# A change to a kernel

A Trainium2 kernel in raw Bass. Each change is traced through the code before it is run; then its result is given, and at the end why.

## The inputs

From the reference program:

~~~python
kernel_name = 'mk_sandwich_d1_jaxref_r4_667b44'
~~~

The reference program's inputs, by name, type and shape:

~~~text
L0_attn_x: float32 [2, 2048, 256]
L0_attn_Wq: float32 [1024, 256]
L0_attn_Wk: float32 [1024, 256]
L0_attn_Wv: float32 [1024, 256]
L0_attn_Wa: float32 [1024, 256]
L0_attn_ba: float32 [1024]
L0_attn_Wb: float32 [16, 256]
L0_attn_bb: float32 [16]
L0_attn_Wg: float32 [16, 256]
L0_attn_bg: float32 [16]
L0_attn_WaR: float32 [1024, 256]
L0_attn_baR: float32 [1024]
L0_attn_Wo: float32 [256, 1024]
L0_attn_ln_w: float32 [256]
L0_attn_ln_b: float32 [256]
L0_ffn_router_w: float32 [64, 256]
L0_ffn_e_bias: float32 [64]
L0_ffn_Wg: float32 [64, 256, 128]
L0_ffn_Wu: float32 [64, 256, 128]
L0_ffn_Wd: float32 [64, 128, 256]
L0_ffn_SWg: float32 [256, 256]
L0_ffn_SWu: float32 [256, 256]
L0_ffn_SWd: float32 [256, 256]
~~~

## The kernel

This version passes the check below. Parts that the changes do not touch are left out, as marked.

~~~python
import collections
from contextlib import ExitStack
import concourse.bass as bass
from concourse import mybir
ALU = mybir.AluOpType
ACT = mybir.ActivationFunctionType
F32 = mybir.dt.float32
AX_X = mybir.AxisListType.X
P = 128
C = 64
NB = 6
NW = 2
Q = 32
EPS = 1e-5
K_TINY = 1e-24
STREAMS = [(0, 0), (0, 1), (1, 0), (1, 1)]
# ... lines 17 to 28 left out
SMALL = {"V": "act", "KT": "act", "A": "dve", "PQ": "dve", "RQ": "dve", "Z": "act", "X": "act",
         "KS": "dve", "KR": "act", "U": "act", "PR": "dve", "W": "act", "O": "out", "SU": "dve", "RU": "dve",
# ... lines 31 to 33 left out
def order_of_jobs(n, chunks):
# ... lines 35 to 37 left out
    ends = [("A", f"{g}{h}") for g, h in STREAMS] * front
    if n < 0:
        return ends + two("V")
    jobs = [("XT", "")] * front + two("KS") + two("a") * front + two("KR") + two("r") * front + [("BG", "")] * front
    jobs += [("RT", "")] + [("PQ", str(i)) for i in range(4)] + two("k") * front + [("RL", "")] + two("RQ")
    jobs += [("KT", f"{g}{h}") for g in range(2) for h in range(2)] + two("q") * front + [("SG", "")]
    jobs += two("Z") + two("X") + two("U") + two("PR") + two("SU") + two("NS") * front + two("O") + [("SD", "")]
    jobs += two("W") + two("RU") + ends + [("RK", "")] * route + [("OUT", "")] + two("V") * front
    return jobs
class Order:
    def __init__(self, chunks):
        self.chunks = chunks
        self.engine, self.emptied, self.done, self.before = {}, {}, {}, {}
        for table, banks in ((SMALL, NB), (WIDE, NW)):
# ... lines 52 to 54 left out
            for p, (n, kind, name) in enumerate(mine):
                seen[table[kind]] += 1
                signalled += kind != "O"
                self.engine[n, name] = ("" if table is SMALL else "front_", table[kind])
                self.done[n, name] = (p, signalled)
                self.before[n, name] = (mine[p - banks][0], mine[p - banks][2]) if p >= banks else None
                self.emptied[n, name] = seen[table[kind]]
    def bank(self, t, n, name):
        p = self.done[n, name][0]
        return t.ps[p % NB] if self.engine[n, name][0] == "" else t.ps[NB + p % NW]
# ... lines 65 to 76 left out
def wait_done(eng, t, o, n, name):
    eng.wait_ge(t.sem["front_mm" if o.engine[n, name][0] else "mm_done"], o.done[n, name][1])
def wait_emptied(eng, t, o, n, name):
    front, engine = o.engine[n, name]
    if engine == "out":
        eng.wait_ge(t.sem["out_emptied"], o.emptied[n, name])
    else:
        eng.wait_ge(t.sem["front_" + engine if front else engine + "_emptied"], o.emptied[n, name])
# ... lines 85 to 89 left out
def alloc_shared(nc, ctx):
# ... lines 91 to 94 left out
    t.ps = [ctx.enter_context(nc.psum_tensor(f"bank{i}", [P, 512], F32)) for i in range(8)]
    names = ["consts_loaded", "x_loaded", "x_res_loaded",
             "mm_done", "front_mm", "dve_emptied", "act_emptied", "out_emptied", "front_dve", "front_act",
# ... lines 98 to 100 left out
             "N_ready", "T_ready", "inv_s_ready", "inv_r_ready", "B_ready", "BR_ready", "O_begun", "O_done",
# ... lines 102 to 110 left out
    t.sem, t.sems = semaphores(nc, ctx, names)
# ... lines 112 to 139 left out
def alloc_attention(nc, ctx, t):
# ... lines 141 to 144 left out
    t.wo = sb("wo", [P, 8, 256])
    t.wbg = sb("wbg", [P, 2, 2, 16])
    t.gate_bias = sb("gate_bias", [P, 2, 8])
    t.bg_bias = sb("bg_bias", [P, 2, 16])
# ... lines 149 to 154 left out
    t.ones_pair = sb("ones_pair", [P, P])
    t.blank = sb("blank", [P, ROW])
    t.S, t.R = sb("S", [P, 16, C]), sb("R", [P, 16, C])
# ... lines 158 to 166 left out
    t.kplus_both = sb("kplus", [P, 2, 1024])
    t.kplus = [t.kplus_both[:, g, :].rearrange("p (u n) -> p u n", n=C) for g in range(2)]
    t.kminus = [t.c[:, 0, :, :], t.c[:, 1, :, :]]
    t.pq = sb("pq", [P, 2, 16, C])
    t.rqplus = sb("rqplus", [P, 16, C])
    t.V, t.KRt = sb("V", [P, 16, C]), sb("KRt", [P, 16, C])
    t.bgz = sb("bgz", [P, 2, 16])
    t.beta = [sb(f"beta{i}", [P, 2, 16]) for i in range(2)]
    t.L = [sb("L_s", [P, 16, C]), sb("L_r", [P, 16, C])]
    t.T, t.N, t.Z = (sb(n, [P, 32, Q]) for n in ("T", "N", "Z"))
    t.D = t.T
    t.tri, t.step = sb("tri", [P, Q, Q]), sb("step", [P, 256])
    t.inv = [sb("inv_s", [P, 16, C]), sb("inv_r", [P, 16, C])]
    t.pqT = sb("pqT", [P, 16, 2, C])
    t.rqT = sb("rqT", [P, 16, C])
    t.kT = [sb("kT_s", [P, 16, C]), sb("kT_r", [P, 16, C])]
    t.B, t.U = sb("B", [P, 16, C]), sb("U", [P, 16, C])
    t.BR = sb("BR", [P, 16, C])
# ... lines 185 to 199 left out
    t.sum0, t.sum1, t.row = ring("sum0_"), ring("sum1_"), ring("row")
    t.eps = ctx.enter_context(nc.sbuf_tensor("eps", [P, 1], F32))
    t.fin_stats = ctx.enter_context(nc.sbuf_tensor("fin_stats", [P, 4, 6], F32))
    t.fin_mv = ctx.enter_context(nc.sbuf_tensor("fin_mv", [P, 2, 4, 2], F32))
    t.fin_tmp = ctx.enter_context(nc.sbuf_tensor("fin_tmp", [P, 2, 2, 4], F32))
def bc(ap, n):
    p, u = ap.shape
    return ap.rearrange("p (u o) -> p u o", o=1).broadcast_to([p, u, n])
def over(ap, u):
    p, n = ap.shape
# ... lines 210 to 215 stand in the diff
    link(nc.vector.tensor_tensor(t.sfc[:], t.score[:], t.e_bias[:], ALU.add))
    for g in range(G):
        last = nc.vector.max(t.top[:, g, :], t.sfc[:, 8 * g:8 * g + 8])
    link(last)
    link(nc.vector.tensor_tensor(t.gsum[:], t.top[:, :, 0], t.top[:, :, 1], ALU.add))
def route_groups(nc, t, link):
    link(nc.vector.max(t.gtop[:], t.gsum[:]))
    link(nc.vector.memset(t.gtop[:, 4:8], BIG))
    link(nc.vector.match_replace(out=t.grep[:], in_to_replace=t.gtop[:], in_values=t.gsum[:], imm_value=-BIG))
    link(nc.vector.tensor_scalar(t.gmask[:], t.grep[:], -BIG, None, ALU.is_equal))
    link(nc.vector.tensor_tensor(t.sfc[:].rearrange("p (g e) -> p g e", e=8),
                                 t.sfc[:].rearrange("p (g e) -> p g e", e=8), bc(t.gmask[:], 8), ALU.mult))
# ... lines 228 to 238 left out
    before, after = t.pages[(n + 1) % 2], t.pages[n % 2]
# ... lines 240 to 259 left out
        ins = nc.vector.scalar_tensor_tensor(out=t.page_seen[:, i, :], in0=t.pages[n % 2][:], scalar=t.tile_of[:, i:i + 1],
                                             in1=t.page_seen[:, i, :], op0=ALU.is_le, op1=ALU.add)
# ... lines 262 to 267 left out
def scatter_row(nc, t, table, row, k):
    nc.gpsimd.indirect_dma_start(
        out=table, out_offset=bass.IndirectOffsetOnAxis(ap=t.place8_i[:, k:k + 1], axis=0),
# ... lines 271 to 281 left out
def shared_up(nc, t, ps):
    for w, at in ((t.shg, 0), (t.shu, 256)):
        for half in range(2):
            for kt in range(2):
                mm = nc.tensor.matmul(ps[:, at + P * half:at + P * half + P], w[:, kt, P * half:P * half + P],
                                      t.xfs[:, kt, :], start=(kt == 0), stop=(kt == 1))
    return mm
def shared_down(nc, t, ps):
    for half in range(2):
        mm = nc.tensor.matmul(ps[:, 0:256], t.sh_h[:, P * half:P * half + P], t.shd[:, half, :],
                              start=(half == 0), stop=(half == 1))
# ... lines 293 to 298 left out
def invert_steps(nc, t, link, begin, end):
    s = t.tri
    for k in range(begin, end):
        rest = Q - 1 - k
# ... lines 303 to 308 left out
        else:
            step = t.step[:, 0:k * rest].rearrange("p (c i) -> p c i", i=rest)
            link(nc.vector.tensor_tensor(step, s[:, 0:k, k:k + 1].broadcast_to([P, k, rest]), over(s[:, k, k + 1:Q], k), ALU.mult))
            link(nc.vector.tensor_tensor(s[:, 0:k, k + 1:Q], s[:, 0:k, k + 1:Q], step, ALU.add))
def norm_matmul(nc, t, ps, i):
    squares = t.tri[:].rearrange("p c i -> p (c i)")
    for m in range(2):
        mm = nc.tensor.matmul(ps[:, 256 * m:256 * m + 256], t.ones_pair[:, :],
                              squares[:, 512 * i + 256 * m:512 * i + 256 * m + 256], start=True, stop=True)
    return mm
def key_norms(nc, t, link, sums):
    link(nc.scalar.activation(sums, sums, ACT.Ln, bias=t.tiny[:, 1:2]))
    nc.scalar.activation(sums, sums, ACT.Exp, scale=-0.5).then_inc(t.sem["norm_ready"], 1)
# ... lines 322 to 333 stand in the diff
    return nc.scalar.activation(t.bgz[:].rearrange("p g u -> p (g u)"), ps[:, 0:32], ACT.Exp, scale=-1.0)
def row_coefficients(nc, t, beta):
    for g, h in STREAMS:
        half = slice(8 * h, 8 * h + 8)
        nc.gpsimd.tensor_tensor(t.L[g][:, half, :], bc(beta[:, g, half], C), over(t.neg_strict[:], 8),
                                ALU.mult).then_inc(t.sem["coef_ready"], 1)
def attention(nc, t, chunks, X, d):
    o = Order(chunks)
    with nc.Block() as block:
        half = [slice(8 * h, 8 * h + 8) for h in range(2)]
# ... lines 344 to 346 left out
        def _(sp):
            def blank_pages(n, begin, end):
                for i in range(begin, end):
                    sp.dma_start(d.table[P * i + 1:P * i + P + 1, :], t.blank[:, :]).then_inc(
                        t.sem[f"blank{n % 3}_stored"], 16)
            for n in range(chunks):
                front, route, ahead = flags(n)
                first = blank_before(n)
                sp.dma_start(d.acc1[P * n:P * n + P, :], t.blank[:, 0:256]).then_inc(t.sem["zero_stored"], 16)
                blank_pages(n, first, (3 * first + blank_before(n + 1)) // 4)
# ... lines 357 to 365 left out
                blank_pages(n, (3 * first + blank_before(n + 1)) // 4, (first + blank_before(n + 1)) // 2)
                sp.wait_ge(t.sem["N_ready"], n + 1)
                blank_pages(n, (first + blank_before(n + 1)) // 2, blank_before(n + 1))
# ... lines 369 to 373 left out
            for n in range(chunks - 3, chunks):
                wait_blank(sp, t, n)
            sp.wait_ge(t.sem["zero_stored"], 16 * (chunks + 1))
            sp.wait_ge(t.sem["x_res_loaded"], 32 * chunks)
            sp.wait_ge(t.sem["x2_stored"], 32 * chunks)
            sp.wait_ge(t.sem["sh_stored"], 32 * chunks)
        @block.tensor
        def _(pe):
            def begin(n, name):
# ... lines 383 to 397 stand in the diff
                        for j in range(2):
                            r = slice(C * j, C * j + C)
                            mm = nc.tensor.matmul(ps[r, C * i:C * i + C], lhsT(r, u), rhs(r, u),
                                                  start=(m == 0), stop=(m == len(pairs) - 1))
                return mm
            def units(n, name, h, pairs):
                products(begin(n, name), h, pairs).then_inc(t.sem["mm_done"], 1)
            def of(x):
                return lambda r, u: x[r, u, :]
            def projection(n, name, w, i):
                ps = begin(n, name)
                for m in range(4):
                    for kt in range(2):
                        hp = 4 * i + m
                        mm = nc.tensor.matmul(ps[:, P * m:P * m + P], w[:, kt, P * hp:P * hp + P],
                                              t.xnT[:, kt, :], start=(kt == 0), stop=(kt == 1))
# ... lines 414 to 428 stand in the diff
                                                      start=(kt == 0), stop=(kt == 1))
                    mm.then_inc(t.sem["mm_done"], 1)
            triangles(-1)
            values(-1)
            for n in range(chunks):
                front, route, ahead = flags(n)
                if front:
                    ps = begin(n, "XT")
                    need(pe, t, "xhat_ready", o.base("xhat_ready", n))
                    for kt in range(2):
# ... lines 439 to 453 stand in the diff
                    ps = begin(n, "BG")
                    gate_matmuls(nc, t, ps).then_inc(t.sem["front_mm"], 1)
                ps = begin(n, "RT")
                pe.wait_ge(t.sem["xf_ready"], n + 1)
                for kt in range(2):
                    mm = nc.tensor.transpose(ps[:, P * kt:P * kt + P], t.xrow[n % 2][:, P * kt:P * kt + P], t.ident[:, :])
                mm.then_inc(t.sem["front_mm"], 1)
                need(pe, t, "queries_made", o.base("queries_made", n))
                for i in range(4):
                    ps = begin(n, f"PQ{i}")
                    for m in range(4):
                        u = 4 * i + m
                        for j in range(2):
                            r = slice(C * j, C * j + C)
                            mm = nc.tensor.matmul(ps[r, 2 * C * m:2 * C * m + 2 * C], t.kminus[0][r, u, :],
                                                  t.pq[r, :, u, :], start=True, stop=True)
                    mm.then_inc(t.sem["mm_done"], 1)
# ... lines 471 to 473 left out
                ps = begin(n, "RL")
# ... lines 475 to 478 left out
                for h in range(2):
                    units(n, f"RQ{h}", h, [(of(t.kminus[1]), of(t.rqplus))])
                for g in range(2):
                    for h in range(2):
                        units(n, f"KT{g}{h}", h, [(of(t.kminus[g]), lambda r, u: t.eye[r, :])])
# ... lines 484 to 486 left out
                ps = begin(n, "SG")
                shared_up(nc, t, ps).then_inc(t.sem["front_mm"], 1)
                pe.wait_ge(t.sem["N_ready"], n + 1)
                for g in range(2):
                    ps = begin(n, f"Z{g}")
                    for u in range(16):
                        for j in range(2):
                            top, low = slice(C * j, C * j + Q), slice(C * j + Q, C * j + C)
                            mm = nc.tensor.matmul(ps[top, Q * u:Q * u + Q], t.L[g][low, u, 0:Q], t.N[low, 16 * g + u, :],
                                                  start=True, stop=True)
                    mm.then_inc(t.sem["mm_done"], 1)
                pe.wait_ge(t.sem["T_ready"], n + 1)
                for g in range(2):
                    wait_emptied(pe, t, o, n, f"Z{g}")
                    ps = begin(n, f"X{g}")
                    for u in range(16):
                        for j in range(2):
                            top = slice(C * j, C * j + Q)
                            mm = nc.tensor.matmul(ps[top, Q * u:Q * u + Q], t.T[top, 16 * g + u, :],
                                                  t.Z[top, 16 * g + u, :], start=True, stop=True)
                    mm.then_inc(t.sem["mm_done"], 1)
# ... lines 508 to 519 stand in the diff
                    pe.wait_ge(t.sem["keys_squared"], n + 1)
# ... lines 521 to 542 stand in the diff
                    triangles(n)
                if route:
                    ps = begin(n, "RK")
                    pe.wait_ge(t.sem["sel_ready"], o.base("sel_ready", n + 1))
                    rank_matmuls(nc, t, ps).then_inc(t.sem["front_mm"], 1)
                ps = begin(n, "OUT")
                for h in range(2):
                    wait_emptied(pe, t, o, n, f"O{h}")
                for hp in range(8):
                    both = t.V[:, 2 * hp:2 * hp + 2, :].rearrange("p b n -> p (b n)")
                    mm = nc.tensor.matmul(ps[:, 0:256], both, t.wo[:, hp, :], start=(hp == 0), stop=(hp == 7))
                mm.then_inc(t.sem["mm_done"], 1)
# ... lines 555 to 557 left out
        def _(dve):
# ... lines 559 to 563 left out
            def mm(n, name):
                wait_done(dve, t, o, n, name)
                return o.bank(t, n, name)
            def ln_stats(i, src):
                link(nc.vector.bn_stats(t.stats[:, i, :], src))
                nc.vector.bn_aggr(t.mv[:, i, :], t.stats[:, i, :]).then_inc(t.sem["ln_var_ready"], 1)
            def ln_apply(i, order, dst, src):
                dve.wait_ge(t.sem["ln_guess_ready"], order)
                dve.wait_ge(t.sem["ln_var_ready"], order)
                return nc.vector.tensor_scalar(dst, src, t.mv[:, i, 0:1], t.ln_tmp[:, i, 1:2],
                                               ALU.subtract, ALU.mult)
            def masked(n):
# ... lines 576 to 582 stand in the diff
                nc.vector.tensor_tensor_scan(t.c[:, gate, :, :].rearrange("p u n -> p (u n)"), t.restart[:],
                                             t.z[:, gate, :], 0.0, ALU.mult, ALU.add).then_inc(t.sem["scan_done"], 1)
            masked(-1)
            for n in range(chunks):
                front, route, ahead = flags(n)
                norms = o.base("ln_var_ready", n)
                dve.wait_ge(t.sem["act_diag"], 2 * n + 2)
                dve.wait_ge(t.sem["pool_diag"], 2 * n + 2)
                link(nc.vector.transpose(t.tri[:], t.D[:].rearrange("p n c -> p c n")))
                ln_stats(2, t.y[:, :])
# ... lines 593 to 596 left out
                nc.vector.tensor_tensor(t.y[:], t.x_res[:], t.y[:], ALU.add).then_inc(t.sem["x2_made"], 1)
                dve.wait_ge(t.sem["x2_made"], n + 1)
                ln_stats(3, t.y[:, :])
                if ahead:
                    dve.wait_ge(t.sem["x_loaded"], 32 * n + 32)
                    ln_stats(0, t.x_new[:, :])
                invert_steps(nc, t, link, 7, 11)
                if n >= 2:
                    wait_done(dve, t, o, n - 2, "RT")
                ln_apply(3, norms + 2, t.xrow[n % 2][:, 0:256], t.y[:, :]).then_inc(t.sem["xf_ready"], 1)
# ... lines 607 to 613 stand in the diff
                if ahead:
                    res = t.res[(n + 2) % 3]
                    ln_apply(0, norms + 3, res[:, :], t.x_new[:, :]).then_inc(t.sem["res_ready"], 1)
                    dve.wait_ge(t.sem["res_ready"], n + 1)
                    ln_stats(1, res[:, :])
                invert_steps(nc, t, link, 11, 15)
                for i in range(4):
                    ps = mm(n, f"PQ{i}")
                    nc.vector.tensor_tensor(t.pqT[:, 4 * i:4 * i + 4, :, :].rearrange("p u g n -> p u (g n)"),
# ... lines 623 to 625 left out
                if front:
                    wait_emptied(dve, t, o, n, "BG")
                    beta = t.beta[(n + 1) % 2]
                    link(nc.vector.tensor_scalar(beta[:], t.bgz[:], 1.0, None, ALU.add))
                    nc.vector.reciprocal(beta[:], beta[:]).then_inc(t.sem["beta_ready"], 1)
# ... lines 631 to 634 left out
                for h in range(2):
                    ps = mm(n, f"RQ{h}")
                    nc.vector.tensor_tensor(t.rqT[:, half[h], :], blk(ps[:, :]), over(t.pq_mask[:, 1, :], 8),
# ... lines 638 to 641 left out
                nc.vector.transpose(t.T[:].rearrange("p n c -> p c n"), t.tri[:]).then_inc(t.sem["T_ready"], 1)
                if front:
                    wait_done(dve, t, o, n, "KT11")
                    running_sum(n, 0)
                    running_sum(n, 1)
                dve.wait_ge(t.sem["sh_sig_ready"], n + 1)
                shared_hidden_on_vector(nc, t, link, mm(n, "SG")).then_inc(t.sem["front_dve"], 1)
                if route:
                    wait_emptied(dve, t, o, n, "RL")
                    route_scores(nc, t, link)
# ... lines 652 to 666 stand in the diff
                if front:
                    keys = t.k[:].rearrange("p u n -> p (u n)")
                    dve.wait_ge(t.sem["norm_ready"], n + 1)
                    link(nc.vector.tensor_tensor(keys, keys, t.tri[:].rearrange("p c i -> p (c i)"), ALU.mult))
                    dve.wait_ge(t.sem["dec_ready"], 2 * n + 2)
                    c2 = t.c[:].rearrange("p g u n -> p g (u n)")
                    nc.vector.tensor_tensor(c2, over(keys, 2), c2, ALU.mult)
                    nc.vector.tensor_tensor(t.kplus_both[:], over(keys, 2), t.z[:], ALU.mult).then_inc(t.sem["plus_made"], 1)
                    nc.vector.tensor_tensor(t.pq[:, 0, :, 1:C], t.k[:, :, 1:C], t.dec[:, 0, :, 0:C - 1], ALU.mult)
                    nc.vector.tensor_copy(t.pq[:, 0, :, 0:1], t.k[:, :, 0:1])
                dve.wait_ge(t.sem["O_begun"], n + 1)
                for h in range(2):
                    ps = mm(n, f"SU{h}")
                    nc.vector.tensor_tensor(t.S[:, half[h], :], blk(ps[:, :]), t.S[:, half[h], :],
                                            ALU.add).then_inc(t.sem["dve_emptied"], 1)
                wait_emptied(dve, t, o, n, "SU1")
                nc.vector.tensor_tensor(t.S[:], t.S[:], bc(t.dec_end[n % 2][:, 0, :], C),
                                        ALU.mult).then_inc(t.sem["states_ready"], 1)
                if front:
                    wait_emptied(dve, t, o, n, "q1")
                    nc.vector.tensor_tensor(t.pq[:, 1, :, :], t.q[:], t.dec[:, 0, :, :], ALU.mult)
                    nc.vector.tensor_tensor(t.rqplus[:], t.q[:], t.dec[:, 1, :, :], ALU.mult)
                    nc.vector.tensor_copy(t.dec_end[(n + 1) % 2][:], t.dec[:, :, :, C - 1]).then_inc(t.sem["queries_made"], 1)
                for h in range(2):
                    ps = mm(n, f"RU{h}")
                    nc.vector.tensor_tensor(t.R[:, half[h], :], blk(ps[:, :]), t.R[:, half[h], :],
                                            ALU.add).then_inc(t.sem["dve_emptied"], 1)
                wait_emptied(dve, t, o, n, "RU1")
                nc.vector.tensor_tensor(t.R[:], t.R[:], bc(t.dec_end[n % 2][:, 1, :], C),
# ... lines 696 to 711 left out
        def _(act):
# ... lines 713 to 717 left out
            def mm(n, name):
                wait_done(act, t, o, n, name)
                return o.bank(t, n, name)
            def empty(n, name, dst):
                ps = mm(n, name)
                nc.scalar.copy(dst, blk(ps[:, :])).then_inc(t.sem["act_emptied"], 1)
            def front_copy(n, name, dst):
                ps = mm(n, name)
                nc.scalar.copy(dst, blk(ps[:, :])).then_inc(t.sem["front_act"], 1)
# ... lines 727 to 731 left out
            def diagonal(n, g):
                wait_emptied(act, t, o, n, f"A{g}1")
                for q in (0, 2):
                    r = slice(Q * q, Q * q + Q)
                    ins = nc.scalar.copy(t.D[r, 16 * g:16 * g + 16, :], t.L[g][r, :, 0:Q])
# ... lines 737 to 752 left out
            def empty_values(n):
                for h in range(2):
                    empty(n, f"V{h}", t.V[:, half[h], :])
# ... lines 756 to 758 left out
            for n in range(chunks):
# ... lines 760 to 763 left out
                if front:
                    ps = mm(n, "XT")
                    for kt in range(2):
                        ins = nc.scalar.activation(t.xnT[:, kt, :], ps[:, P * kt:P * kt + P], ACT.Identity,
                                                   bias=t.lnb[:, kt:kt + 1], scale=t.lnw[:, kt:kt + 1])
                    ins.then_inc(t.sem["front_act"], 1)
                ln_guess(3, norms + 2)
                if ahead:
                    ln_guess(0, norms + 3)
# ... lines 773 to 779 stand in the diff
                    gate_exp(nc, t, mm(n, "BG")).then_inc(t.sem["front_act"], 1)
                    log_gate(n, 0)
                ps = mm(n, "RT")
                nc.scalar.copy(t.xfs[:], ps[:, 0:2 * P].rearrange("p (k n) -> p k n", n=P)).then_inc(t.sem["front_act"], 1)
                if ahead:
                    ln_guess(1, norms + 4)
                if front:
                    front_copy(n, "k0", t.k[:, half[0], :])
                    front_copy(n, "k1", t.k[:, half[1], :])
# ... lines 789 to 791 left out
                for g in range(2):
                    for h in range(2):
                        empty(n, f"KT{g}{h}", t.kT[g][:, half[h], :])
                if front:
                    front_copy(n, "q0", t.q[:, half[0], :])
                    front_copy(n, "q1", t.q[:, half[1], :])
# ... lines 798 to 801 left out
                def inverse_diagonal(q):
                    r = slice(Q * q, Q * q + Q)
                    return nc.scalar.copy(t.inv[0][r, :, Q * (q % 2):Q * (q % 2) + Q], t.N[r, 0:16, :])
                inverse_diagonal(0)
                inverse_diagonal(1)
                for g in range(2):
                    ps = mm(n, f"Z{g}")
                    for j in range(2):
                        r = slice(C * j, C * j + Q)
                        ins = nc.scalar.copy(t.Z[r, 16 * g:16 * g + 16, :], ps[r, :].rearrange("p (u n) -> p u n", n=Q))
# ... lines 812 to 814 left out
                for g in range(2):
                    ps = mm(n, f"X{g}")
                    for j in range(2):
                        r = slice(C * j, C * j + Q)
                        ins = nc.scalar.copy(t.inv[g][r, :, Q:2 * Q], ps[r, :].rearrange("p (u n) -> p u n", n=Q))
                    ins.then_inc(t.sem["act_emptied"], 1)
                if front:
                    tri = t.tri[:].rearrange("p c i -> p (c i)")
                    act.wait_ge(t.sem["T_ready"], n + 1)
                    wait_emptied(act, t, o, n, "k1")
# ... lines 825 to 831 stand in the diff
                    for i in range(2):
                        ps = mm(n, f"NS{i}")
                        nc.scalar.activation(tri[:, 512 * i:512 * i + 512], ps[:, :], ACT.Relu,
                                             bias=t.tiny[:, 0:1]).then_inc(t.sem["front_act"], 1)
                    wait_emptied(act, t, o, n, "NS1")
                    key_norms(nc, t, link, tri)
                ps = mm(n, "SD")
                need(act, t, "sh_stored", 32 * n)
                nc.scalar.copy(t.sh_y[:], ps[:, 0:256]).then_inc(t.sem["front_act"], 1)
# ... lines 841 to 850 stand in the diff
                    empty_values(n)
        @block.gpsimd
        def _(pool):
            def diagonal(n):
                for g in range(2):
                    wait_emptied(pool, t, o, n, f"A{g}1")
                    for q in (1, 3):
                        r = slice(Q * q, Q * q + Q)
                        ins = nc.gpsimd.tensor_copy(t.D[r, 16 * g:16 * g + 16, :], t.L[g][r, :, Q:2 * Q])
# ... lines 860 to 862 left out
            for n in range(chunks):
# ... lines 864 to 878 left out
                for q in range(4):
                    r = slice(Q * q, Q * q + Q)
                    ins = nc.gpsimd.tensor_copy(t.inv[1][r, :, Q * (q % 2):Q * (q % 2) + Q], t.N[r, 16:32, :])
                ins.then_inc(t.sem["inv_r_ready"], 1)
                pool.wait_ge(t.sem["inv_r_ready"], n + 1)
                if front:
                    wait_done(pool, t, o, n, "Z1")
                    pool.wait_ge(t.sem["beta_ready"], n + 1)
                    row_coefficients(nc, t, t.beta[(n + 1) % 2])
                if n >= 2:
                    pool.wait_ge(t.sem["BR_ready"], 2 * n + 1)
                    scatter_row(nc, t, d.table, t.xrow[(n - 1) % 2], 5)
                    pool.wait_ge(t.sem["BR_ready"], 2 * n + 2)
                    scatter_row(nc, t, d.table, t.xrow[(n - 1) % 2], 6)
                    pool.wait_ge(t.sem["O_begun"], n + 1)
# ... lines 894 to 897 left out
def first_front(nc, t, X, d, consts, late):
    with nc.Block() as block:
        half = [slice(8 * h, 8 * h + 8) for h in range(2)]
        @block.sync
        def _(sp):
# ... lines 903 to 906 left out
            for dst, src in consts:
                sp.dma_start(dst, src).then_inc(t.sem["consts_loaded"], 16)
            for dst, src in late:
                sp.dma_start(dst, src).then_inc(t.sem["late_loaded"], 16)
# ... lines 911 to 914 left out
        def _(pool):
# ... lines 916 to 922 left out
            nc.gpsimd.memset(t.S[:], 0.0)
# ... lines 924 to 931 left out
            nc.gpsimd.memset(t.R[:], 0.0)
            nc.gpsimd.memset(t.y[:], 0.0)
            nc.gpsimd.memset(t.x_res[:], 0.0)
            nc.gpsimd.memset(t.inv[0][:], 0.0)
            nc.gpsimd.memset(t.inv[1][:], 0.0)
# ... lines 937 to 941 left out
            row_coefficients(nc, t, t.beta[0])
            pool.wait_ge(t.sem["key_ready"], 1)
            for g in range(2):
                pool.wait_ge(t.sem["dec_ready"], g + 1)
                nc.gpsimd.tensor_tensor(t.kminus[g][:], t.k[:], t.c[:, g, :, :], ALU.mult)
                nc.gpsimd.tensor_tensor(t.kplus[g][:], t.k[:], t.dec[:, g, :, :], ALU.mult)
            nc.gpsimd.tensor_copy(t.pq[:, 0, :, 0:1], t.k[:, :, 0:1])
            nc.gpsimd.tensor_tensor(t.pq[:, 0, :, 1:C], t.k[:, :, 1:C], t.dec[:, 0, :, 0:C - 1], ALU.mult)
            pool.wait_ge(t.sem["front_act"], 3)
            nc.gpsimd.tensor_tensor(t.pq[:, 1, :, :], t.q[:], t.dec[:, 0, :, :], ALU.mult)
            nc.gpsimd.tensor_tensor(t.rqplus[:], t.q[:], t.dec[:, 1, :, :], ALU.mult)
        @block.vector
        def _(dve):
# ... lines 955 to 961 left out
            for i, (src, dst) in enumerate(((t.x_new, t.res[0]), (t.res[0], t.xhat), (t.xrow[1], t.res[1]), (t.res[1], t.xhat))):
# ... lines 963 to 968 left out
                ins = nc.vector.tensor_scalar(dst[:, :], src[:, 0:256], t.mv[:, i, 0:1], t.ln_tmp[:, i, 1:2],
# ... lines 970 to 976 left out
            for gate in range(2):
                for i in range(2):
                    dve.wait_ge(t.sem["front_mm"], 1 + 2 * gate + i + 1)
                    nc.vector.tensor_tensor(
                        t.z[:, gate, 512 * i:512 * i + 512].rearrange("p (m n) -> p m n", n=P),
                        t.ps[2 * gate + i][:, :].rearrange("p (m n) -> p m n", n=P),
                        bc(t.gate_bias[:, gate, 4 * i:4 * i + 4], P), ALU.add).then_inc(t.sem["front_dve"], 1)
# ... lines 984 to 990 left out
            link(nc.vector.tensor_scalar(t.beta[0][:], t.bgz[:], 1.0, None, ALU.add))
            nc.vector.reciprocal(t.beta[0][:], t.beta[0][:]).then_inc(t.sem["beta_ready"], 1)
# ... lines 993 to 998 left out
        def _(pe):
# ... lines 1000 to 1005 left out
            for f, w in enumerate((t.wa, t.war, t.wk)):
# ... lines 1007 to 1027 left out
        def _(act):
# ... lines 1029 to 1053 left out
            for h in range(2):
                act.wait_ge(t.sem["front_mm"], 5 + h + 1)
                ins = nc.scalar.copy(t.k[:, half[h], :], blk(t.ps[4 + h][:, :]))
            ins.then_inc(t.sem["front_act"], 1)
            for h in range(2):
                act.wait_ge(t.sem["front_mm"], 7 + h + 1)
                ins = nc.scalar.copy(t.q[:, half[h], :], blk(t.ps[6 + h][:, :]))
# ... lines 1061 to 1074 left out
def last_tile(nc, t, d, chunks):
    before, row = t.xrow[(chunks - 1) % 2], t.xrow[chunks % 2]
    with nc.Block() as block:
# ... lines 1078 to 1082 left out
        def _(dve):
# ... lines 1084 to 1088 left out
            def layernorm(i, order, dst, src):
# ... lines 1090 to 1093 left out
                return nc.vector.tensor_scalar(dst, src, t.mv[:, i, 0:1], t.ln_tmp[:, i, 1:2], ALU.subtract, ALU.mult)
# ... lines 1095 to 1115 left out
        def _(act):
# ... lines 1117 to 1130 left out
            nc.scalar.copy(t.xfs[:], t.ps[0][:, 0:2 * P].rearrange("p (k n) -> p k n", n=P)).then_inc(
# ... lines 1132 to 1141 left out
            nc.scalar.copy(t.sh_y[:], t.ps[5][:, 0:256]).then_inc(t.sem["sh_ready"], 1)
# ... lines 1143 to 1172 left out
def experts(nc, t, d):
    T_bank, gu_bank, hT_bank, y_bank = (0, 1), (2, 3, 4), 5, (6, 7)
    with nc.Block() as block:
# ... lines 1176 to 1183 left out
        def _(pool):
            for i in range(TILES):
# ... lines 1186 to 1188 left out
                nc.gpsimd.indirect_dma_start(
                    out=(d.acc0, d.acc1)[i % 2],
                    out_offset=bass.IndirectOffsetOnAxis(ap=t.to_row[i % 8][:, 0:1], axis=0),
# ... lines 1192 to 1195 left out
        def _(pe):
            expert = {}
            def transpose(i):
                pe.wait_ge(t.sem[f"row_loaded{i % X_RING}"], 16 * (i // X_RING + 1))
                if i >= 2:
                    pe.wait_ge(t.sem["xT_ready"], i - 1)
                for kt in range(2):
                    mm = nc.tensor.transpose(t.ps[T_bank[i % 2]][:, P * kt:P * kt + P],
                                             t.x_slot[i % X_RING][:, P * kt:P * kt + P], t.ident[:, :])
                mm.then_inc(t.sem["xT_done"], 1)
            def weights(i, begin, n):
                return t.w[:, bass.ds(expert[i], 1), begin:begin + n].rearrange("p o k -> p (o k)")
            def gate_up(i):
# ... lines 1209 to 1213 left out
                for begin, n in ((0, P + 1), (P + 1, P)):
                    for kt in range(2):
                        mm = nc.tensor.matmul(ps[:, begin:begin + n], t.xT_slot[i % 3][:, P * kt:P * kt + P],
                                              weights(i, 257 * kt + begin, n), start=(kt == 0), stop=(kt == 1))
# ... lines 1218 to 1242 left out
        def _(act):
# ... lines 1244 to 1248 left out
            def copy_x(i):
# ... lines 1250 to 1252 left out
                nc.scalar.copy(t.xT_slot[i % 3][:, :], t.ps[T_bank[i % 2]][:, 0:256]).then_inc(t.sem["xT_ready"], 1)
# ... lines 1254 to 1261 left out
            def copy_h(i):
# ... lines 1263 to 1265 left out
                nc.scalar.copy(t.hT_slot[i % 3][:, :], t.ps[hT_bank][:, 0:P]).then_inc(t.sem["hT_ready"], 1)
# ... lines 1267 to 1299 left out
def finish(nc, t, d, out, blocks):
    out_rows = out.rearrange("b t d -> (b t) d").rearrange("(n p m) d -> n p m d", p=P, m=4)
    with nc.Block() as block:
        @block.sync
        def _(sp):
            for b in range(blocks):
                if b >= 4:
                    sp.wait_ge(t.sem[f"out_stored{b % 4}"], 16 * (b // 4))
                for dst, src in ((t.sum0, d.acc0), (t.sum1, d.acc1), (t.row, d.x2_rows)):
                    rows = src[P:, :].rearrange("(n p m) k -> n p m k", p=P, m=4)
                    sp.dma_start(dst[b % 4][:], rows[b]).then_inc(t.sem[f"row_loaded{b % 4}"], 16)
# ... lines 1311 to 1365 left out
def row_block(rows, n, s):
    begin = P + 2048 * s + C * (n - 1) if n else C * s
    return rows[begin:begin + C, :]
def program(nc, a, out):
# ... lines 1370 to 1381 left out
    with ExitStack() as whole:
        t = alloc_shared(nc, whole)
        alloc_tail(nc, whole, t)
        with ExitStack() as ctx:
            alloc_attention(nc, ctx, t)
            consts = [(t.lnw[:], a["lnw"]), (t.lnb[:], a["lnb"]), (t.ident[:], a["ident"]), (t.wa[:], a["wa"]),
                      (t.gate_bias[:], a["gate_bias"]), (t.war[:], a["war"]), (t.wk[:], a["wk"]), (t.wq[:], a["wq"]),
                      (t.bg_bias[:], a["bg_bias"])]
            late = [(t.wv[:], a["wv"]), (t.wo[:], a["wo"]), (t.wbg[:], a["wbg"]),
                    (t.eye[:], a["eye"]), (t.neg_strict[:], a["neg_strict"]), (t.ones_pair[:], a["ones_pair"]),
# ... lines 1392 to 1398 left out
        weights = whole.enter_context(ExitStack())
# ... lines 1400 to 1405 left out
        alloc_finish(nc, whole, t)
        finish(nc, t, d, out, blocks)
        clear(nc, t.sems)
def layouts(np, d):
    def f(name):
        return np.asarray(d[name])
    def kt(w):
        return w.T.reshape(2, P, -1).transpose(1, 0, 2)
    a = {}
    a["x"] = f("L0_attn_x")
# ... lines 1416 to 1429 stand in the diff
    for n, s in (("shg", "SWg"), ("shu", "SWu"), ("shd", "SWd")):
        a[n] = f("L0_ffn_" + s).reshape(2, P, 256).transpose(1, 0, 2)
    rw = f("L0_ffn_router_w").reshape(E, 2, P, 1)
    gate, up = (f("L0_ffn_W" + n).reshape(E, 2, P, P) for n in "gu")
    pack = np.concatenate([rw, gate, up], axis=3).transpose(0, 2, 1, 3).reshape(E, P, 2 * 257)
    a["wpack"] = np.concatenate([pack, f("L0_ffn_Wd")], axis=2)
    rows = np.arange(P)
    a["upper"] = (rows[:, None] < rows[None, :]).astype(np.float32) - 1
    a["row_id"] = (P - C + rows % C + 2048 * (rows // C))[:, None].astype(np.float32)
    tiles = 3 * rows[:, None] + np.arange(3)[None, :]
    a["tile_of"] = tiles.astype(np.float32)
    a["blank"] = np.concatenate([0 * np.ones((P, 256)), rows[:, None].astype(np.int32).view(np.float32),
                                 0 * rows[:, None]], axis=1).astype(np.float32)
    r, c = np.arange(C)[:, None], np.arange(C)[None, :]
    two = lambda m: np.concatenate([m, m]).astype(np.float32)
    a["ident"] = np.eye(P, dtype=np.float32)
    a["eye"] = two(r == c)
    a["neg_strict"] = -two(r > c)
    a["ones_pair"] = np.kron(np.eye(2), np.ones((C, C))).astype(np.float32)
    a["pq_mask"] = np.stack([two(r < c), two(r <= c)], axis=1)
    return {k: np.ascontiguousarray(v) for k, v in a.items()}
# ... lines 1451 to 1464 left out
~~~

## The check

Each version is built for the chip and then run in the instruction-level simulator with its race detector on. The run must end, and the outputs must be finite and agree with the reference within bounds. A version can fail by a data race, a semaphore race, a deadlock, NaN or inf, wrong values, a read of memory that it has not written, or a refusal by the build. The simulator fills memory that was never written with NaN and refuses most reads of bytes that still belong to an earlier tile.

## Change 1, to the kernel above

~~~diff
--- before.py
+++ after.py
@@ -210,6 +210,10 @@
     return ap.rearrange("p (o n) -> p o n", o=1).broadcast_to([p, u, n])
 def blk(ap):
     return ap.rearrange("p (u n) -> p u n", n=C)
+def even_odd(x, h):
+    return x[:, h:16:2, :]
+def by_pair(x, h):
+    return x.rearrange("p (a s b) n -> p a s b n", s=2, b=2)[:, :, h, :, :]
 def route_scores(nc, t, link):
     link(nc.vector.tensor_scalar(t.score[:], t.score[:], 1.0, None, ALU.add))
     link(nc.vector.reciprocal(t.score[:], t.score[:]))
@@ -322,12 +326,13 @@
 def gate_matmuls(nc, t, ps):
     for b in range(2):
         for j in range(2):
-            r = slice(C * j, C * j + C)
+            r = slice(C * (j ^ b), C * (j ^ b) + C)
             dst = ps[r, b:32 + b:2]
             for kt in range(2):
                 nc.tensor.matmul(dst, t.xnT[:, kt, C * b:C * b + C], t.wbg[:, kt, j, :], start=(kt == 0), stop=False)
-            mm = nc.tensor.matmul(dst, t.ones_pair[C * j:C * j + 1, C * j:C * j + C],
-                                  t.bg_bias[C * j:C * j + 1, :, :].rearrange("p g u -> p (g u)")[:, b:32:2],
+            at = C * (j ^ b)
+            mm = nc.tensor.matmul(dst, t.ones_pair[at:at + 1, at:at + C],
+                                  t.bg_bias[at:at + 1, :, :].rearrange("p g u -> p (g u)")[:, b:32:2],
                                   start=False, stop=True)
     return mm
 def gate_exp(nc, t, ps):
@@ -383,15 +388,29 @@
                 if o.before[n, name]:
                     wait_emptied(pe, t, o, *o.before[n, name])
                 return o.bank(t, n, name)
-            def accumulate(ps, h, pairs, first=False, last=False):
-                for i, u in enumerate(range(8 * h, 8 * h + 8)):
+            def four(banks, unit, pairs, first=True, last=True, whole=False):
+                for i in range(8):
                     for m, (lhsT, rhs) in enumerate(pairs):
-                        for j in range(2):
-                            r = slice(C * j, C * j + C)
-                            mm = nc.tensor.matmul(ps[r, C * i:C * i + C], lhsT(r, u), rhs(r, u),
-                                                  start=(first and i == 0 and m == 0),
-                                                  stop=(last and i == 7 and m == len(pairs) - 1))
-                return mm
+                        begin, end = m == 0, m == len(pairs) - 1
+                        if whole:
+                            begin, end = first and i == 0 and begin, last and i == 7 and end
+                        for s in range(2):
+                            u = unit(i, s)
+                            for j in range(2):
+                                r, to = slice(C * j, C * j + C), slice(C * (j ^ s), C * (j ^ s) + C)
+                                mm = nc.tensor.matmul(banks[s][to, C * i:C * i + C], lhsT(r, u), rhs(r, u),
+                                                      start=begin, stop=end)
+                            if s == 0:
+                                ins = mm
+                return ins, mm
+            def odd_unit(i, s):
+                return 2 * i + s
+            def pair_unit(i, s):
+                return 4 * (i // 2) + 2 * s + i % 2
+            def crossed(n, name, pairs):
+                banks = [begin(n, f"{name}0"), begin(n, f"{name}1")]
+                for ins in four(banks, odd_unit, pairs):
+                    ins.then_inc(t.sem["mm_done"], 1)
             def products(ps, h, pairs):
                 for i, u in enumerate(range(8 * h, 8 * h + 8)):
                     for m, (lhsT, rhs) in enumerate(pairs):
@@ -414,15 +433,15 @@
                 mm.then_inc(t.sem["front_mm"], 1)
             def triangles(n):
                 need(pe, t, "plus_made", o.base("plus_made", n + 1))
-                for g, h in STREAMS:
-                    units(n, f"A{g}{h}", h, [(of(t.kplus[g]), of(t.kminus[g]))])
+                for g in range(2):
+                    crossed(n, f"A{g}", [(of(t.kplus[g]), of(t.kminus[g]))])
             def values(n):
                 for h in range(2):
                     ps = begin(n, f"V{h}")
                     for b in range(2):
                         for kt in range(2):
                             for j in range(2):
-                                r = slice(C * j, C * j + C)
+                                r = slice(C * (j ^ b), C * (j ^ b) + C)
                                 dst = ps[r, :].rearrange("p (m b d) -> p m b d", b=2, d=C)[:, :, b, :]
                                 mm = nc.tensor.matmul(dst, t.xnT[:, kt, C * b:C * b + C],
                                                       t.wv[:, kt, j, 256 * h:256 * h + 256],
@@ -439,15 +458,13 @@
                         mm = nc.tensor.transpose(ps[:, P * kt:P * kt + P], t.xhat[:, P * kt:P * kt + P], t.ident[:, :])
                     mm.then_inc(t.sem["front_mm"], 1)
                 need(pe, t, "states_ready", 2 * n - 1)
-                for h in range(2):
-                    units(n, f"KS{h}", h, [(of(t.kplus[0]), of(t.S))])
+                crossed(n, "KS", [(of(t.kplus[0]), of(t.S))])
                 if front:
                     wait_emptied(pe, t, o, n, "XT")
                     for i in range(2):
                         projection(n, f"a{i}", t.wa, i)
                 need(pe, t, "states_ready", 2 * n)
-                for h in range(2):
-                    units(n, f"KR{h}", h, [(of(t.kplus[1]), of(t.R))])
+                crossed(n, "KR", [(of(t.kplus[1]), of(t.R))])
                 if front:
                     for i in range(2):
                         projection(n, f"r{i}", t.war, i)
@@ -508,12 +525,10 @@
                 pe.wait_ge(t.sem["B_ready"], n + 1)
                 wait_emptied(pe, t, o, n, "X0")
                 pe.wait_ge(t.sem["inv_s_ready"], n + 1)
-                for h in range(2):
-                    units(n, f"U{h}", h, [(of(t.inv[0]), of(t.B))])
-                for h in range(2):
-                    wait_emptied(pe, t, o, n, f"U{h}")
-                    units(n, f"PR{h}", h, [(lambda r, u: t.pq[r, 0, u, :], of(t.S)),
-                                           (lambda r, u: t.pqT[r, u, 0, :], of(t.U))])
+                crossed(n, "U", [(of(t.inv[0]), of(t.B))])
+                wait_emptied(pe, t, o, n, "U1")
+                crossed(n, "PR", [(lambda r, u: t.pq[r, 0, u, :], of(t.S)),
+                                  (lambda r, u: t.pqT[r, u, 0, :], of(t.U))])
                 for h in range(2):
                     units(n, f"SU{h}", h, [(of(t.kT[0]), of(t.U))])
                 if front:
@@ -521,22 +536,20 @@
                     for i in range(2):
                         ps = begin(n, f"NS{i}")
                         norm_matmul(nc, t, ps, i).then_inc(t.sem["front_mm"], 1)
-                for h in range(2):
-                    ins = accumulate(begin(n, f"O{h}"), h, [(of(t.S), lambda r, u: t.pq[r, 1, u, :]),
-                                                            (of(t.R), of(t.rqplus)),
-                                                            (of(t.U), lambda r, u: t.pqT[r, u, 1, :])], first=True)
-                ins.then_inc(t.sem["O_begun"], 1)
+                O = [begin(n, "O0"), begin(n, "O1")]
+                ins = four(O, pair_unit, [(of(t.S), lambda r, u: t.pq[r, 1, u, :]), (of(t.R), of(t.rqplus)),
+                                          (of(t.U), lambda r, u: t.pqT[r, u, 1, :])], last=False, whole=True)
+                ins[1].then_inc(t.sem["O_begun"], 1)
                 ps = begin(n, "SD")
                 wait_emptied(pe, t, o, n, "SG")
                 shared_down(nc, t, ps).then_inc(t.sem["front_mm"], 1)
                 wait_emptied(pe, t, o, n, "X1")
                 pe.wait_ge(t.sem["inv_r_ready"], n + 1)
-                for h in range(2):
-                    pe.wait_ge(t.sem["BR_ready"], 2 * n + h + 1)
-                    units(n, f"W{h}", h, [(of(t.inv[1]), of(t.BR))])
-                for h in range(2):
-                    wait_emptied(pe, t, o, n, f"W{h}")
-                    accumulate(o.bank(t, n, f"O{h}"), h, [(of(t.B), of(t.rqT))], last=True).then_inc(t.sem["O_done"], 1)
+                pe.wait_ge(t.sem["BR_ready"], 2 * n + 2)
+                crossed(n, "W", [(of(t.inv[1]), of(t.BR))])
+                wait_emptied(pe, t, o, n, "W1")
+                for ins in four(O, pair_unit, [(of(t.B), of(t.rqT))], first=False, whole=True):
+                    ins.then_inc(t.sem["O_done"], 1)
                 for h in range(2):
                     units(n, f"RU{h}", h, [(of(t.kT[1]), of(t.B))])
                 if front:
@@ -576,7 +589,7 @@
                 dve.wait_ge(t.sem["coef_ready"], o.base("coef_ready", n + 1))
                 for g, h in STREAMS:
                     ps = mm(n, f"A{g}{h}")
-                    nc.vector.tensor_tensor(t.L[g][:, half[h], :], blk(ps[:, :]), t.L[g][:, half[h], :],
+                    nc.vector.tensor_tensor(even_odd(t.L[g], h), blk(ps[:, :]), even_odd(t.L[g], h),
                                             ALU.mult).then_inc(t.sem["dve_emptied"], 1)
             def running_sum(n, gate):
                 dve.wait_ge(t.sem["log_ready"], 2 * n + gate + 1)
@@ -607,7 +620,7 @@
                 wait_emptied(dve, t, o, n - 1, "V1")
                 for h in range(2):
                     ps = mm(n, f"KS{h}")
-                    nc.vector.tensor_tensor(t.B[:, half[h], :], t.V[:, half[h], :], blk(ps[:, :]),
+                    nc.vector.tensor_tensor(even_odd(t.B, h), even_odd(t.V, h), blk(ps[:, :]),
                                             ALU.subtract).then_inc(t.sem["dve_emptied"], 1)
                 wait_emptied(dve, t, o, n, "KS1")
                 nc.vector.tensor_tensor(t.B[:], t.B[:], bc(t.beta[n % 2][:, 0, :], C), ALU.mult).then_inc(t.sem["B_ready"], 1)
@@ -652,15 +665,15 @@
                     route_groups(nc, t, link)
                     route_best(nc, t, link)
                 for h in range(2):
-                    r, rest = t.BR[:, half[h], :], t.KRt[:, half[h], :]
+                    r, rest = even_odd(t.BR, h), even_odd(t.KRt, h)
                     ps = mm(n, f"PR{h}")
-                    nc.vector.tensor_tensor(r, t.V[:, half[h], :], blk(ps[:, :]),
+                    nc.vector.tensor_tensor(r, even_odd(t.V, h), blk(ps[:, :]),
                                             ALU.subtract).then_inc(t.sem["dve_emptied"], 1)
                     wait_emptied(dve, t, o, n, f"PR{h}")
                     link(nc.vector.tensor_scalar(r, r, -1.0, 1.0, ALU.max, ALU.min))
                     wait_emptied(dve, t, o, n, "KR1")
                     link(nc.vector.tensor_tensor(r, r, rest, ALU.subtract))
-                    nc.vector.tensor_tensor(r, r, bc(t.beta[n % 2][:, 1, half[h]], C), ALU.mult).then_inc(t.sem["BR_ready"], 1)
+                    nc.vector.tensor_tensor(r, r, bc(t.beta[n % 2][:, 1, h:16:2], C), ALU.mult).then_inc(t.sem["BR_ready"], 1)
                 if route:
                     dve.wait_ge(t.sem["sel_ready"], o.base("sel_ready", n + 1))
                     route_weights(nc, t, link, t.xrow[n % 2])
@@ -773,7 +786,7 @@
                 if front:
                     exp_gate(n, 0)
                 for h in range(2):
-                    empty(n, f"KR{h}", t.KRt[:, half[h], :])
+                    empty(n, f"KR{h}", even_odd(t.KRt, h))
                 if front:
                     exp_gate(n, 1)
                     need(act, t, "beta_ready", n)
@@ -825,7 +838,7 @@
                     nc.scalar.activation(tri, t.k[:].rearrange("p u n -> p (u n)"),
                                          ACT.Square).then_inc(t.sem["keys_squared"], 1)
                 for h in range(2):
-                    empty(n, f"U{h}", t.U[:, half[h], :])
+                    empty(n, f"U{h}", even_odd(t.U, h))
                 if front:
                     decays(n, 0)
                     decays(n, 1)
@@ -841,10 +854,10 @@
                 wait_emptied(act, t, o, n, "SD")
                 act.sem_inc(t.sem["sh_ready"], 1)
                 for h in range(2):
-                    empty(n, f"W{h}", t.B[:, half[h], :])
+                    empty(n, f"W{h}", even_odd(t.B, h))
                 for h in range(2):
                     act.wait_ge(t.sem["O_done"], 2 * n + h + 1)
-                    nc.scalar.copy(t.V[:, half[h], :], blk(o.bank(t, n, f"O{h}")[:, :])).then_inc(t.sem["out_emptied"], 1)
+                    nc.scalar.copy(by_pair(t.V[:], h), o.bank(t, n, f"O{h}")[:, :].rearrange("p (a b n) -> p a b n", b=2, n=C)).then_inc(t.sem["out_emptied"], 1)
                 if front:
                     diagonal(n, 0)
                     diagonal(n, 1)
@@ -1416,14 +1429,17 @@
     a["wq"], a["wk"], a["wa"], a["war"] = (kt(f("L0_attn_" + n)) for n in ("Wq", "Wk", "Wa", "WaR"))
     wv = kt(f("L0_attn_Wv")).reshape(P, 2, 8, 2, C)
     a["wv"] = wv.transpose(0, 1, 3, 2, 4).reshape(P, 2, 2, 512)
-    a["wo"] = f("L0_attn_Wo").T.reshape(8, P, 256).transpose(1, 0, 2)
+    wo = f("L0_attn_Wo").T.reshape(4, 2, P, 256)
+    wo = np.stack([wo[:, 0], np.roll(wo[:, 1], C, axis=1)], axis=1).reshape(8, P, 256)
+    a["wo"] = wo.transpose(1, 0, 2)
     bg = np.stack([f("L0_attn_Wb"), f("L0_attn_Wg")])
     bg = bg.reshape(2, 8, 2, 2, P)
     a["wbg"] = bg.transpose(4, 3, 2, 0, 1).reshape(P, 2, 2, 16)
     gb = np.stack([f("L0_attn_ba"), f("L0_attn_baR")]).reshape(2, 8, P)
     a["gate_bias"] = gb.transpose(2, 0, 1)
     b2 = np.stack([f("L0_attn_bb"), f("L0_attn_bg")]).reshape(2, 8, 2).transpose(2, 0, 1)
-    a["bg_bias"] = np.broadcast_to(b2[:, None, :, :, None], (2, C, 2, 8, 2)).reshape(P, 2, 16)
+    b2 = np.stack([b2, b2[::-1]], axis=-1)
+    a["bg_bias"] = np.broadcast_to(b2[:, None], (2, C, 2, 8, 2)).reshape(P, 2, 16)
     a["lnw"], a["lnb"] = f("L0_attn_ln_w").reshape(2, P).T, f("L0_attn_ln_b").reshape(2, P).T
     a["rw"] = f("L0_ffn_router_w").T.reshape(2, P, E).transpose(1, 0, 2)
     a["e_bias"] = np.broadcast_to(f("L0_ffn_e_bias")[None, :], (P, E))
~~~

### Trace

1. The diff by hunk.
 - `even_odd`, `by_pair`: new views of [P,16,64] tiles.
 - `gate_matmuls`: output rows and bias row become `j ^ b`.
 - `accumulate` goes; `four`, `odd_unit`, `pair_unit`, `crossed` arrive, using two banks at once and halves `j ^ s`.
 - `triangles`, `values`, KS, KR, U, PR, O, W move to the new order; the PE waits on U and BR_ready are merged.
 - DVE: L, B, BR views. ACT: KRt, U, B, V views.
 - Host: `wo` rolled for odd pairs, `bg_bias` swapped for odd units.

2. Unit sets. `odd_unit`: bank s gets u = s, 2+s, ..., 14+s at column 64i. `x[:, h:16:2, :]` lists the same units in the same order: u=0,2,...,14 for h=0. `pair_unit`: i=0,1,2,7 with s=1 give u=2,3,6,15. `by_pair` at h=1 picks (a,1,b), u=4a+2+b, with i=2a+b: a=0 gives 2,3; a=3 gives 14,15. The source view (a b n) of 512 columns is 4·2·64, so the shapes match.

3. Does every tile hold the head its reader expects? Call a tile natural if half j holds head j, crossed if odd units are swapped.
 - kplus, kminus and pq are channel-side and natural, so A writes half `j ^ s`: L is crossed. The gates write rows `j ^ b` at column parity b, so beta is crossed, and L = beta·mask agrees.
 - D, T, N, Z, X and inv stay on their own half: crossed.
 - V from `values` uses `j ^ b`: crossed. KS and KR take natural kplus and S/R: crossed. B = V − KS and BR agree with V and beta.
 - U reads inv and B, both crossed, in half j and writes `j ^ s`: the swap undoes itself, so U is natural. pqT comes from unchanged PQ and kT from unchanged KT: natural.
 - PR reads natural S, pq, pqT, U and writes crossed, as V is. SU reads kT and U: S natural.
 - W reads crossed inv[1] and BR: B natural. RU reads kT[1] and B: R natural.
 All consistent.

4. O and OUT. O reads natural S, R, U, then B with rqT, and writes half `j ^ s` where s is the parity of u//2. Odd pairs have their heads swapped for both b. OUT contracts `t.V[:, 2hp:2hp+2, :]` with `t.wo[:, hp, :]`. The host rolls `wo[:, 1]`, shape (4,128,256), by 64 along axis 1, and stack/reshape restores pair order 2a+1. The swap is matched.

5. Bias. b2 has shape (head, gate, pair); the stack adds b last, with b=1 reversed in head. Row half 1, b=1 holds head 0; `gate_matmuls` with j=0, b=1 reads at=64, and that is head 0. `b2[:, None]` is (2,1,2,8,2), which broadcasts to (2,64,2,8,2).

6. Does a `start` clear bits another open group needs? In `four` with whole=False, PR does i=0,m=0 on bank 0 rows 0-63, rows 64-127, then bank 1, then m=1 on the same places. No second start in a bank × quadrant comes before its group ends. With whole=True only i=0,m=0 starts, once per bank half; later columns find clear bits and overwrite, and then add. The second call has first=False, so it adds. That follows the Trainium skill's PSUM page for groups sharing a bank.

7. Can two row tiles meet in one bank × quadrant? Bank 0 half 0 is written from row half 0, bank 0 half 1 from row half 1; bank 1 the opposite. Each bank half has one row tile through the whole call, and the O second pass repeats the mapping. The PSUM page's collision between different row tiles concerns one bank × quadrant; none arises here. A row half 64 with output half 0 is a legal tile position, since row and column come from independent starts.

8. Semaphores. `four` returns the last s=0 matmul (i=7, last m, j=1) and the last s=1 matmul. The TensorE page says MATMULs complete in program order, so the first increment covers all of bank 0 while only bank 1 is still written. Counts stay name0 = k, name1 = k+1 as `Order` has them. O is unsignalled; `O_begun` rises once by `ins[1]`, `O_done` twice, matching 2n+h+1. The local `begin` inside `four` shadows nothing called there.

9. Does taking both banks before computing deadlock? With six banks and front chunks: U0/U1 wait for KT10/KT11 (ACT, done before Z); PR0/PR1 for Z0/Z1 (ACT, done before X); O0/O1 for U0/U1; W0/W1 for PR0/PR1, emptied by DVE before SU; A00/A01 for O0/O1, A10/A11 for W0/W1, all emptied by ACT ahead. KS0/KS1 wait for A01/A10 and KR0/KR1 for A11/OUT of the chunk before. The masked products precede KS on DVE. OUT's emptier stands in left-out lines; the printed DVE order makes `t.y`, and `x2_made`, before it asks for KS or KR. At n=0, KS0/KS1 take the banks of A00/A01. `BR_ready >= 2n+2` needs only PR, KR1 and DVE work, none of which needs W. No cycle.

10. Merged waits. U1 emptied on the ACT counter implies U0. The interleaved views widen hazards: does the V copy of O overtake DVE's read of V for BR? ACT waits `O_done`, after W, after `BR_ready` 2n+2. Does W's copy into B overtake U's reads? W follows U on PE. Next chunk's B write waits KS done, behind RU and the O second pass.

11. The L update: DVE waits once on `coef_ready` at base(n+1) ahead of all four streams, and that wait must already cover both halves of both gates; the body of `base` is not printed. Diagonal copies wait for `A{g}1`, which follows `A{g}0`. KRt: DVE waits KR1 emptied before reading either parity. DVE's early `t.pq[:, 0]` write follows its wait on PR1.

12. Operands: DVE takes one PSUM input and SBUF views starting at partition 0; `bc` on `h:16:2` adds a zero-step dim of 64 to 8 strided elements. The ACT copy writes at most three free dims. All bytes are fp32 and no tile grew.

13. No place produces a fault. The riskiest new access is the odd-unit output in the other half, feeding B, U and O; the double crossing of U and W and the rolled `wo` close it. The remaining doubt sits in left-out lines such as `base` and the emptier of OUT. The forecast is a pass.

Verdict before the run: it passes the check (chance of passing: 88 in 100).

### Result

The version passed the check. It also gave the right result on a Trainium2 chip.

## Why change 1 passed

A near version failed with a data race:

~~~text
PsumBankConflict: PSUM bank conflict (core 0): PE WRITE(bank2) and the earlier PE WRITE(bank2) both use PSUM bank 2, partitions 64-95, and nothing orders them: the earlier instruction is PE instruction #72 and engine PE is only synchronized with PE instructions through #34. PSUM collision: two Tensor Engine matmuls from different row tiles (stationary operands at SBUF partitions 64 and 0, tiling mode 32x64) write the same PSUM bank quadrant (partitions 64-127 and 64-127) without ordering. The PE array runs different row tiles of one tiling mode concurrently; on trn2 this is NRT error 1004 (PSUM_COLLISION) at 4 or more fp32 columns per matmul and silently wrong sums at 1-2 columns.
[cut]
~~~

From that version to this one:

~~~diff
--- before.py
+++ after.py
@@ -331,6 +331,7 @@
             for kt in range(2):
                 nc.tensor.matmul(dst, t.xnT[:, kt, C * b:C * b + C], t.wbg[:, kt, j, :], start=(kt == 0), stop=False)
-            mm = nc.tensor.matmul(dst, t.ones_pair[C * j:C * j + 1, C * j:C * j + C],
-                                  t.bg_bias[C * j:C * j + 1, :, :].rearrange("p g u -> p (g u)")[:, b:32:2],
+            at = C * (j ^ b)
+            mm = nc.tensor.matmul(dst, t.ones_pair[at:at + 1, at:at + C],
+                                  t.bg_bias[at:at + 1, :, :].rearrange("p g u -> p (g u)")[:, b:32:2],
                                   start=False, stop=True)
     return mm
@@ -1438,5 +1439,6 @@
     a["gate_bias"] = gb.transpose(2, 0, 1)
     b2 = np.stack([f("L0_attn_bb"), f("L0_attn_bg")]).reshape(2, 8, 2).transpose(2, 0, 1)
-    a["bg_bias"] = np.broadcast_to(b2[:, None, :, :, None], (2, C, 2, 8, 2)).reshape(P, 2, 16)
+    b2 = np.stack([b2, b2[::-1]], axis=-1)
+    a["bg_bias"] = np.broadcast_to(b2[:, None], (2, C, 2, 8, 2)).reshape(P, 2, 16)
     a["lnw"], a["lnb"] = f("L0_attn_ln_w").reshape(2, P).T, f("L0_attn_ln_b").reshape(2, P).T
     a["rw"] = f("L0_ffn_router_w").T.reshape(2, P, E).transpose(1, 0, 2)
~~~

The place most easily broken is the bias matmul in `gate_matmuls`. Its stationary operand is one row of `ones_pair`, so that row's partition picks the row tile, while `dst` picks the half of the bank.

The change sends odd units to the other half, `r = slice(C * (j ^ b), ...)`. The near version kept `t.ones_pair[C * j:C * j + 1, ...]`. At b=0, j=1 it wrote partitions 64-127 from row 64; at b=1, j=0 it wrote the same partitions from row 0. The message describes such a pair: stationary operands at partitions 64 and 0, mode 32x64, bank 2, partitions 64-127. It numbers only the earlier write, PE instruction #72, but the repair alters only the row of this bias matmul and the bias values it reads, and the message is gone, so the fault lay in this matmul. Disjoint columns do not help, because the rule is per bank and quadrant.

`at = C * (j ^ b)` ties the row to the output half: half 0 is always fed from row 0, half 1 from row 64. The unchanged kernel had this through `C * j` on both sides. The host's `b2[::-1]` then puts the other head's bias in those rows for odd units, keeping the values right.

The rule, that different row tiles of one tiling mode may not write one bank quadrant unordered, stands in the message and in the Trainium skill's PSUM page. `four` keeps it by giving each half of `banks[s]` one row half.

The trace in hindsight. The forecast was right, but the place of greatest risk was not tested. Step 7 asked the right question and answered it correctly for `four` only. Step 5 followed the bias rows for their values alone, never for their row tile, though `at=64` for b=1, j=0 is what avoids the conflict.

Step 9's bank predecessors recount correctly, from U0 after KT10 to KR1 after OUT. Steps 9 and 11 rested on left-out lines, the emptier of OUT and the body of `base`; the pass settles both doubts for the simulator. Step 13 named the odd-unit outputs as riskiest and left out the gate bank.

To carry over. When a change moves matmul outputs to other partitions, list for each PSUM bank quadrant the start partition of every stationary operand that writes it, including one-row bias matmuls. If two row tiles of one tiling mode meet there, look for a wait or an explicit drain between them.
